# A change to a kernel

A Trainium2 kernel in raw Bass. Each change is traced through the code before it is run; then its result is given, and at the end why.

## The inputs

From the reference program:

~~~python
kernel_name = 'mk_seq_preln_d4_jaxref_r8_d91d40'
~~~

The reference program's inputs, by name, type and shape:

~~~text
L0_attn_x: float32 [4, 512, 128]
L0_attn_w_qkv: float32 [384, 128]
L0_attn_w_o: float32 [128, 128]
L0_ffn_q_node_w: float32 [15, 128]
L0_ffn_q_node_b: float32 [15]
L0_ffn_q_w1: float32 [16, 128, 64]
L0_ffn_q_b1: float32 [16, 64]
L0_ffn_q_w2: float32 [16, 64, 128]
L0_ffn_q_b2: float32 [16, 128]
L0_ffn_k_node_w: float32 [15, 128]
L0_ffn_k_node_b: float32 [15]
L0_ffn_k_w1: float32 [16, 128, 64]
L0_ffn_k_b1: float32 [16, 64]
L0_ffn_k_w2: float32 [16, 64, 128]
L0_ffn_k_b2: float32 [16, 128]
L0_ffn_v_node_w: float32 [15, 128]
L0_ffn_v_node_b: float32 [15]
L0_ffn_v_w1: float32 [16, 128, 64]
L0_ffn_v_b1: float32 [16, 64]
L0_ffn_v_w2: float32 [16, 64, 128]
L0_ffn_v_b2: float32 [16, 128]
L1_attn_Wq: float32 [128, 128]
L1_attn_Wk: float32 [128, 128]
L1_attn_Wv: float32 [128, 128]
L1_attn_Wout: float32 [128, 128]
L1_attn_bout: float32 [128]
L1_ffn_router_w: float32 [128, 16]
L1_ffn_router_b: float32 [16]
L1_ffn_w_gate: float32 [16, 128, 176]
L1_ffn_w_up: float32 [16, 128, 176]
L1_ffn_w_down: float32 [16, 176, 128]
L1_ffn_sw_gate: float32 [128, 176]
L1_ffn_sw_up: float32 [128, 176]
L1_ffn_sw_down: float32 [176, 128]
L2_attn_in_proj_w: float32 [256, 128]
L2_attn_conv_w: float32 [128, 1, 4]
L2_attn_conv_b: float32 [128]
L2_attn_x_proj_w: float32 [33, 128]
L2_attn_dt_proj_w: float32 [128, 1]
L2_attn_dt_proj_b: float32 [128]
L2_attn_A_log: float32 [128, 16]
L2_attn_out_proj_w: float32 [128, 128]
L2_ffn_Wg: float32 [128, 8]
L2_ffn_W1: float32 [8, 128, 256]
L2_ffn_W2: float32 [8, 128, 256]
L2_ffn_W3: float32 [8, 256, 128]
L3_attn_W_in: float32 [128, 128]
L3_attn_b_in: float32 [128]
L3_attn_W_gx: float32 [128, 128]
L3_attn_b_gx: float32 [128]
L3_attn_W_ga: float32 [128, 128]
L3_attn_b_ga: float32 [128]
L3_attn_a_param: float32 [128]
L3_attn_W_out: float32 [128, 128]
L3_attn_b_out: float32 [128]
L3_ffn_weight: float32 [8, 128, 128]
L3_ffn_bias: float32 [8, 128]
L3_ffn_router_weight: float32 [8, 128]
L3_ffn_router_bias: float32 [8]
~~~

## The kernel

This version passes the check below. Parts that the changes do not touch are left out, as marked.

~~~python
from contextlib import ExitStack
import numpy as np
import concourse.bass as bass
from concourse import mybir
F32 = mybir.dt.float32
BF16 = mybir.dt.bfloat16
U32 = mybir.dt.uint32
ALU = mybir.AluOpType
ACT = mybir.ActivationFunctionType
AX = mybir.AxisListType
P = 128
D = 128
NB, S = 4, 512
# ... lines 14 to 34 left out
NSTATE, DCONV = 16, 4
# ... lines 36 to 67 left out
    before = np.triu(np.ones((P, P), np.float32), 1)
# ... lines 69 to 74 left out
def build(nc, a, out):
    with ExitStack() as ctx:
# ... lines 77 to 80 left out
        def sem(name):
            if name not in held:
                held[name] = ctx.enter_context(nc.semaphore(name))
            return held[name]
# ... lines 85 to 88 left out
        sumrow, before, iota = sb("sumrow", [P, 4]), sb("before", [P, P], BF16), sb("iota", [P, 16])
# ... lines 90 to 122 left out
        a_neg = sb("a_neg", [P, NSTATE])
# ... lines 124 to 145 left out
        part_r, part_b = view(14336, S)[0:2 * NSTATE], view(14848, S // 2, BF16)[0:2 * NSTATE]
# ... lines 147 to 149 left out
        probsT0 = view(6656, TT * S).rearrange("p (k s) -> p k s", k=TT)
        gates = view(8704, S // 2, BF16)
        leaf = view(8960, S)
        token_sum, value_sum, attn0 = (sb(n, [P, NB]) for n in ("token_sum", "value_sum", "attn0"))
        expT = view(0, 4096).rearrange("p (r j s) -> p r j s", r=2, j=4)
        qparts = view(9856, 768, BF16).rearrange("p (i s) -> p i s", i=PARTS)
        kparts = view(10624, 768, BF16).rearrange("p (i s) -> p i s", i=PARTS)
        qrem, krem = view(11392, S), view(11904, S)
        vT1, vtok = view(6656, S), view(7168, S).rearrange("p (t h d) -> p t h d", t=TT, h=HEADS)
        headmax = view(7680, 2 * TT * 4).rearrange("p (r t j) -> p r t j", r=2, t=TT)
        maxrem = view(7712, 2 * TT * 4).rearrange("p (r t j) -> p r t j", r=2, t=TT)
        maxparts = view(7744, TT * PARTS * 4, BF16).rearrange("p (r t i j) -> p r t i j", r=2, t=TT, i=PARTS)
        sum_inv = view(7792, TT * 4).rearrange("p (t j) -> p t j", t=TT)
        max_rows = view(7808, S, BF16).rearrange("p (r s) -> p r s", r=2)
        head_raw, head_out = view(8320, S), view(8832, S)
        inv_rows = view(9344, S).rearrange("p (t j c) -> p t j c", t=TT, j=4)
        gact0 = view(0, 2 * S).rearrange("p (r s) -> p r s", r=2)
        prod0 = view(2048, 2 * S).rearrange("p (r s) -> p r s", r=2)
        hid0 = view(4096, 2 * S).rearrange("p (r s) -> p r s", r=2)
        def by_expert(at):
            return view(at, NT * E1).rearrange("p (t e) -> p t e", t=NT)
        def by_choice(n, dt=F32):
            return view(5632 + n * K1 * NT, K1 * NT, dt).rearrange("p (k t) -> p k t", k=K1)
        prob1, first1, second1, place_first, place_second = (by_expert(4096 + 256 * n) for n in range(5))
        top1 = view(5376, NT * 8).rearrange("p (t k) -> p t k", t=NT)
        top1_at = view(5504, NT * 8, U32).rearrange("p (t k) -> p t k", t=NT)
        expert_at, place, beyond, base, scatter_f, gather_f, pair_weight = (by_choice(n) for n in range(7))
        scatter_at, gather_at = by_choice(7, U32), by_choice(8, U32)
        peak1, sum1, sum1_inv = (view(5920 + NT * n, NT) for n in range(3))
        chosen1 = view(6016, NT * E1 // 2, BF16).rearrange("p (t e) -> p t e", t=NT)
        h_rows = view(6208, NT * D).rearrange("p (t d) -> p t d", t=NT)
        gathered = view(6208, 2 * NT * D).rearrange("p (t k d) -> p t k d", t=NT, k=K1)
        shared_act0, shared_act1, shared_hid0, shared_hid1 = (view(8256 + S * n, S) for n in range(4))
        x_in = view(10304, 2 * PT * D).rearrange("p (r t d) -> p r t d", r=2, t=PT)
        xT_in = view(11584, 2 * P).rearrange("p (r t) -> p r t", r=2)
        gate_act = view(11840, 2 * F1).rearrange("p (r f) -> p r f", r=2)
        hid_rows = view(12192, 4 * P).rearrange("p (r f) -> p r f", r=2)
        hidT = view(0, 4 * P).rearrange("p (r f t) -> p r f t", r=2, f=2)
        y_rows = view(512, 2 * PT * D).rearrange("p (r t d) -> p r t d", r=2, t=PT)
        zeros = view(10240, 2560)
        def batches(at):
            return view(at, NB * S).rearrange("p (b s) -> p b s", b=NB)
        def ring(at, n):
# ... lines 193 to 200 stand in the diff
        weight_parts = view(6208, NT * KSTACK // 2, BF16).rearrange("p (t n) -> p t n", t=NT)
        sel3 = batches(8192)
        RP = 4
        picked = ring(512, RP)
        q_bounce = nc.dram_tensor("q_bounce", [HEADS, PARTS, DH, S], BF16, kind="Internal").ap()
        k_bounce = nc.dram_tensor("k_bounce", [HEADS, PARTS, DH, S], BF16, kind="Internal").ap()
        expert_in = nc.dram_tensor("expert_in", [E1 * CAP, D], F32, kind="Internal").ap()
        expert_out = nc.dram_tensor("expert_out", [E1 * CAP, D], F32, kind="Internal").ap()
        x_ready, ln_done = sem("x_ready"), sem("ln_done")
        GTILES = 4 * TT
        STACKS, BOUNCES = 16 * PARTS * (1 + PARTS), 16 * 2 * PARTS
        stacked, max_stacked = ([sem(f"{n}{g}") for g in range(GROUPS)] for n in ("stacked", "max_stacked"))
        PAIR_LOADS = 16 * 5
        gathered_sem, x_loaded, y_stored = ([sem(f"{n}{g}") for g in range(m)] for n, m in
                                            (("gathered", NB), ("x_loaded", 2), ("y_stored", 2)))
        ATTN0, FFN0, ATTN1, FFN1, ATTN2, FFN2, ATTN3, FFN3 = range(8)
        def x_before(stage):
            return NB * (stage + 1)
        def outs_before(stage):
            return NB * (FFN0, FFN1, ATTN2, ATTN3).index(stage)
        setup = sem("setup")
        SETUP = ("eye_b", "hid1", "logits1", "chosen1", "places1", "dt_rep", "a_neg", "xpad", "parts2", "gap2", "apar", "apar_8",
                 "apar_16", "parts3")
        def run_tiles(engine, steps):
            per = 2 * PT
            def turn_of(u, begin):
                for c in range(per):
                    for k, step in enumerate(steps):
                        if step is None:
                            continue
                        if c >= k:
                            step(u, c - k, per * u + c - k, begin)
                        elif not begin:
                            step(u - 1, per + c - k, per * (u - 1) + per + c - k, False)
            turn_of(0, True)
            with engine.Fori(1, E1 // 4) as u:
                turn_of(u, False)
            last = E1 // 4 - 1
            for c in range(len(steps) - 1):
                for k, step in enumerate(steps):
                    if step is not None and k > c:
                        step(last, per + c - k, per * last + per + c - k, False)
        block = ctx.enter_context(nc.Block())
        @block.sync
        def _(sp):
# ... lines 246 to 290 left out
            load("attn2_loaded", a_neg[:], a["L2_attn_A_log"])
# ... lines 292 to 362 left out
            sp.wait_ge(sem("scattered"), 16 * K1 * NT)
            for q in range(2):
                load_tokens(q)
            for q in range(2, NPAIR + 2):
                if q < NPAIR:
                    sp.wait_ge(sem("xT1_ready"), PT * (q - 1))
                    load_tokens(q)
                    sp.wait_ge(sem("hid1_ready"), PT * (q - 1))
                    load_gate_up(q)
                sp.wait_ge(sem("y1_ready"), PT * (q - 1))
                if q < NPAIR:
                    load_down(q)
                sp.dma_start(pair_out[q - 2], y_rows[:, q % 2]).then_inc(y_stored[q % 2], 16)
            orr = out.rearrange("(t p) d -> p t d", p=P)
            for b in range(NB):
                sp.wait_ge(sem("out_rows"), b + 1)
                sp.dma_start(orr[:, b * TT:(b + 1) * TT, :], rows[:, b * TT:(b + 1) * TT, :]).then_inc(sem("stored"), 16)
            sp.wait_ge(sem("stored"), 16 * NB)
        @block.gpsimd
        def _(pool):
            clears = [(wraw, 0.0), (b2[:], 0.0), (node_b[:], 0.0), (eps[:], EPS), (one[:], 1.0), (woT[:], 0.0),
                      (zeros, 0.0), (shared_down[:], 0.0), (down_[:], 0.0), (v32[:], 0.0), (qstack[64:P, :, :], 0.0), (kstack[64:96, :, :], 0.0),
                      (kstack[96:P, :, :], 1.0), (wparts[:], 0.0), (ones_b[:], 1.0), (bias3[:], 0.0), (router1_row[:], 0.0),
                      (router3_row[:], 0.0)]
            assert len(clears) == N_CLEARED - 1
            for n, (t, value) in enumerate(clears):
                if n >= 1:
                    pool.wait_ge(sem("cleared"), n)
                pool.memset(t, value).then_inc(sem("cleared"), 1)
            pool.wait_ge(sem("cleared"), N_CLEARED - 1)
            pool.memset(v32[:, :, :, DH], 1.0).then_inc(sem("cleared"), 1)
            pool.wait_ge(setup, SETUP.index("places1") + 1)
            pool.wait_ge(sem("h_rows_ready"), NB)
            pool.wait_ge(sem("table_cleared"), 32)
            for t in range(NT):
                for k in range(K1):
                    nc.gpsimd.indirect_dma_start(
                        out=expert_in, out_offset=bass.IndirectOffsetOnAxis(ap=scatter_at[:, k, t:t + 1], axis=0),
                        in_=h_rows[:, t, :], in_offset=None, bounds_check=E1 * CAP - 1, oob_is_err=False).then_inc(sem("scattered"), 16)
            for r in range(2):
                pool.wait_ge(y_stored[r], 16 * (NPAIR // 2))
            for t in range(NT):
                for k in range(K1):
# ... lines 406 to 420 stand in the diff
                return psum[:, n, 0:m]
            def mm(out_, w, r, start=True, stop=True, **kw):
                return nc.tensor.matmul(out_, w, r, start=start, stop=stop, **kw)
            def norm_steps(s):
                n = NB * s
                def subtract_mean(b):
                    pe.wait_ge(x_ready, n + b + 1)
                    if b >= 2:
                        pe.wait_ge(sem("ln_squared"), n + b - 1)
                    mm(bank(b % 2), center[:], x[:, b, :]).then_inc(sem("ln_centered"), 1)
                def variance(b):
                    pe.wait_ge(sem("ln_squared"), n + b + 1)
                    if b >= 2:
                        pe.wait_ge(sem("ln_std"), n + b - 1)
                    for t in range(TT):
                        m = mm(psum[:, 2 + b % 2, t:t + 1], squares[:, b % 2, t * P:(t + 1) * P], mean[:, 0:1],
                               skip_group_check=True)
                    m.then_inc(sem("ln_var"), 1)
                def spread_rstd(b):
                    pe.wait_ge(sem("ln_diag"), n + b + 1)
                    if b >= 2:
                        pe.wait_ge(ln_done, n + b - 1)
                    mm(bank(4 + b % 2), ones[:], diag[:, b % 2, :]).then_inc(sem("ln_spread"), 1)
                return subtract_mean, variance, spread_rstd
            def center_one(s, b, at):
                n = NB * s
                pe.wait_ge(x_ready, n + b + 1)
                if b >= 1:
                    pe.wait_ge(ln_done, n + b)
                mm(bank(at), center[:], x[:, b, :]).then_inc(sem("ln_centered"), 1)
            def variance_one(s, b, at):
                pe.wait_ge(sem("ln_squared"), NB * s + b + 1)
                for t in range(TT):
                    m = mm(psum[:, at, t:t + 1], squares_one[:, t * P:(t + 1) * P], mean[:, 0:1], skip_group_check=True)
                m.then_inc(sem("ln_var"), 1)
            def spread_one(s, b, at):
                pe.wait_ge(sem("ln_diag"), NB * s + b + 1)
                mm(bank(at), ones[:], diag_one).then_inc(sem("ln_spread"), 1)
            def layer_norm(s, beside={}):
                subtract_mean, variance, spread_rstd = norm_steps(s)
                if s == 0:
                    pe.wait_ge(sem("ln_consts"), 48)
                    pe.wait_ge(x_ready, NB)
# ... lines 464 to 509 left out
            def out_of(b, i):
                f, c = divmod(i, HCH)
# ... lines 512 to 529 left out
            def hidden_chunk(b, i):
                f, c = divmod(i, HCH)
# ... lines 532 to 597 left out
            def score_for_max(b, g, i, first, ring=2):
                j, t = divmod(i, TT)
# ... lines 600 to 602 left out
                if i >= ring or not first:
                    pe.wait_ge(sem("maxed"), n * GTILES + i - ring + 1)
                mm(bank(i % ring), qstack[0:96, 4 * g + j, t * P:(t + 1) * P], kstack[0:96, 4 * g + j, :]).then_inc(sem("scores1"), 1)
# ... lines 606 to 612 left out
            def score(b, g, i, first):
                kt, j = divmod(i, 4)
# ... lines 615 to 653 left out
            def attend_batch(b, first, last):
                for g in range(GROUPS):
# ... lines 656 to 658 left out
                    for kt in range(TT):
                        for j in range(4):
# ... lines 661 to 666 left out
                            elif j == 1 and not begin:
# ... lines 668 to 765 left out
            def tile(c):
                p, j = divmod(c, PT)
# ... lines 768 to 810 left out
                for t in range(TT):
                    m = nc.tensor.transpose(psum[:, 6 + b % 2, t * P:(t + 1) * P], gathered[:, b * TT + t, 0, :], eye[:])
                m.then_inc(sem("batch_out"), 1)
            def project_in(b):
                pe.wait_ge(ln_done, NB * ATTN2 + b + 1)
                mm(bank(b % 2), wT[:, WX2, :], h[:, b, :])
                mm(bank(2 + b % 2), wT[:, WZ2, :], h[:, b, :]).then_inc(sem("proj2_done"), 1)
            def convolve(b):
                pe.wait_ge(sem("xin_ready"), b + 1)
                if b >= 2:
                    pe.wait_ge(sem("xconv_ready"), b - 1)
                for k in range(DCONV):
                    m = mm(bank(4 + b % 2), conv_diag[:, k, :], xpad[:, b, k:k + S], k == 0, k == DCONV - 1)
                m.then_inc(sem("conv_ready"), 1)
            def state_inputs(b):
                pe.wait_ge(sem("xconv_ready"), b + 1)
                mm(bank(2 + b % 2), wT[:, WSSM, :], xconv[:, b, :])
                mm(bank(4 + b % 2), dt_rep[:], xconv[:, b, :]).then_inc(sem("ssm_done"), 1)
            turn_back(0)
            for b in range(NB + 1):
                if b < NB:
                    subtract_mean(b)
                if b >= 1:
                    project_in(b - 1)
                    convolve(b - 1)
                if b + 1 < NB:
                    turn_back(b + 1)
                if b < NB:
                    if b >= 2:
                        pe.wait_ge(sem("bc_parts"), b - 1)
                    variance(b)
                if b >= 1:
                    state_inputs(b - 1)
                if b < NB:
                    spread_rstd(b)
            pe.wait_ge(sem("bc_parts"), NB)
            def add_state(b, n):
                pe.wait_ge(sem("read_ready"), b * NSTATE + n + 1)
                mm(bank(6), eye[:], read[:, n % 2, :], n == 0, n == NSTATE - 1).then_inc(sem("y_added"), 1)
            def project_out(b):
                pe.wait_ge(sem("ygate_ready"), b + 1)
                mm(bank(7), wT[:, WOUT2, :], ygate[:]).then_inc(sem("batch_out"), 1)
            def spread_b(b, n):
                mm(bank(n % 2), pick[:, n, :], wparts[:, b, :]).then_inc(sem("b_done"), 1)
# ... lines 855 to 861 stand in the diff
                    mm(bank(2 + n % RC), pick[:, NSTATE + n, :], wparts[:, b, :]).then_inc(sem("c_done"), 1)
                    if n == RC and not begin:
                        project_out(b - 1)
                    if n >= RC:
                        add_state(b, n - RC)
                    elif not begin:
                        add_state(b - 1, NSTATE + n - RC)
            spread_b(0, 0)
            spread_b(0, 1)
            for b in range(NB):
                states(b, b == 0, b == NB - 1)
            for n in range(NSTATE - RC, NSTATE):
                add_state(NB - 1, n)
            project_out(NB - 1)
            stage_norm(FFN2)
            pe.wait_ge(sem("ffn2_loaded"), 64)
            score_tokens(wg2[:], E2, 6)
            NC = 2 * E2
            def up2(b, i):
                e, k = divmod(i, 2)
                s0 = 2 * (i % 2)
                mm(bank(s0), w1_2[:, e, k * P:(k + 1) * P], h[:, b, :])
                mm(bank(s0 + 1), w2_2[:, e, k * P:(k + 1) * P], h[:, b, :]).then_inc(sem("up2_done"), 1)
            for i in range(2):
                up2(0, i)
            turn_weights(1, 4)
            def down2(b, i):
                e, k = divmod(i, 2)
                pe.wait_ge(sem("hid2_ready"), b * NC + i + 1)
                m = mm(bank(7), w3_2[:, e, k, :], hid0[:, i % 2, :], i == 0, i == NC - 1)
                m.then_inc(sem("down2_done"), 1)
            def experts2(b, begin):
                for i in range(NC):
                    e, k = divmod(i, 2)
                    if i >= 2 or not begin:
                        pe.wait_ge(sem("gact2_ready"), b * NC + i - 1)
                        pe.wait_ge(sem("prod2_ready"), b * NC + i - 1)
                        up2(b, i)
                    if k == 0:
                        if e >= 2 or not begin:
                            pe.wait_ge(sem("hid2_ready"), b * NC + 2 * (e - 1))
                        mm(bank(4 + e % 2), pick[:, e, :], wparts[:, b, :]).then_inc(sem("weights_spread"), 1)
                    if i == 1 and not begin:
                        pe.wait_ge(x_ready, x_before(FFN2) + b)
                    if i >= 1:
                        down2(b, i - 1)
                    elif not begin:
# ... lines 909 to 933 left out
            def experts3(b, begin):
                for e in range(E3):
# ... lines 936 to 944 left out
                    elif not begin:
# ... lines 946 to 957 left out
        def _(act):
            def bank(n, m=S):
                return psum[:, n, 0:m]
            def f(out_, in_, func, **kw):
                return nc.scalar.activation(out_, in_, func, **kw)
            def center_and_square(n, b):
# ... lines 964 to 966 left out
                f(centered[:, b, :], bank(b % 2), ACT.Copy)
# ... lines 968 to 971 left out
            def center_and_square_one(s, b, at):
                act.wait_ge(sem("ln_centered"), NB * s + b + 1)
                f(centered_one, bank(at), ACT.Copy)
# ... lines 975 to 986 left out
            for k in range(3):
                act.wait_ge(sem("w_turned"), k + 1)
                f(wT[:, 4 * k:4 * k + 4, :], bank(4 + k).rearrange("p (n d) -> p n d", n=4), ACT.Copy).then_inc(sem("wT_ready"), 1)
            layer_norm(ATTN0)
            act.wait_ge(sem("attn0_mm"), 1)
            f(value_sum[:], psum[:, 0, 0:NB], ACT.Copy).then_inc(sem("attn0_out"), 1)
            act.wait_ge(sem("attn0_mm"), 2)
            f(attn0[:], psum[:, 1, 0:NB], ACT.Copy).then_inc(sem("attn0_out"), 1)
# ... lines 995 to 997 left out
            def trees(b, last):
# ... lines 999 to 1001 left out
                for i in range(0, n_hid, 2):
                    t, c = divmod(i, HCH)
# ... lines 1004 to 1009 left out
                    if i in (HCH + 2, 2 * HCH + 2):
                        act.wait_ge(sem("tree_out"), b * 3 + t)
                        f((qT0, kT0)[t - 1], bank(2 + t), ACT.Copy).then_inc(sem("qkv0_ready"), 1)
# ... lines 1013 to 1015 left out
                f(v0, bank(5), ACT.Copy).then_inc(sem("qkv0_ready"), 1)
                def copy_turned(t):
                    act.wait_ge(sem("probs_turned0"), b * TT + t + 1)
                    f(probsT0[:, :, t * P:(t + 1) * P], bank((2, 6)[t % 2]).rearrange("p (k q) -> p k q", k=TT),
                      ACT.Copy).then_inc(sem("probsT0"), 1)
                for t in range(TT):
# ... lines 1022 to 1024 left out
                    f(probs0[:, t % 2, :], bank(t % 2), ACT.Exp, bias=small[:, 1, t:t + 1], scale=SCALE0,
# ... lines 1026 to 1032 left out
            def copy_vT(b):
                act.wait_ge(sem("qkv1_done"), 3 * b + 3)
                f(vT1, bank(6), ACT.Copy).then_inc(sem("vT_ready"), 1)
            def copy_max_rows(b, g):
# ... lines 1037 to 1040 left out
                f(max_rows[0:4 * PARTS, g % 2, :], psum[0:4 * PARTS, 6, :], ACT.Copy).then_inc(sem("max_rows_ready"), 1)
            def copy_heads(b, g):
# ... lines 1043 to 1046 left out
                f(head_raw, bank(4), ACT.Copy).then_inc(sem("head_raw_ready"), 1)
            def exp_batch(b, first, last):
                for g in range(GROUPS):
                    n = GROUPS * b + g
                    begin = first and g == 0
                    for kt in range(TT):
                        for j in range(4):
# ... lines 1054 to 1057 left out
                            f(expT[:, kt % 2, j, :], bank(2 + i % 2), ACT.Exp).then_inc(sem("exp1"), 1)
# ... lines 1059 to 1075 left out
            f(prob1, prob1, ACT.Exp).then_inc(sem("act_setup"), 1)
            for b in range(NB):
                act.wait_ge(sem("h_turned"), b + 1)
                f(h_rows[:, b * TT:(b + 1) * TT, :], bank(1 + b % 2).rearrange("p (t d) -> p t d", t=TT),
                  ACT.Copy).then_inc(sem("h_rows_ready"), 1)
# ... lines 1081 to 1086 left out
            def copy_in(u, c, n, begin):
                act.wait_ge(sem("x1_turned"), n + 1)
                if c >= 2 or not begin:
                    act.wait_ge(sem("up1_done"), n - 1)
                f(xT_in[:, c % 2, :], psum[:, c % 2, 0:P], ACT.Copy).then_inc(sem("xT1_ready"), 1)
            def gate(u, c, n, begin):
                act.wait_ge(sem("up1_done"), n + 1)
                if c >= 2 or not begin:
                    act.wait_ge(sem("hid1_ready"), n - 1)
                f(gate_act[:, c % 2, :], psum[:, 2 + c % 2, 0:F1], ACT.Silu).then_inc(sem("gate1_ready"), 1)
            def copy_out(u, c, n, begin):
                r = c // PT
                act.wait_ge(sem("y1_done"), n + 1)
                if c % PT == 0 and not begin:
                    act.wait_ge(y_stored[r], 16 * u)
                f(y_rows[:, r, c % PT, :], psum[:, 6 + c % 2, 0:D], ACT.Copy).then_inc(sem("y1_ready"), 1)
            run_tiles(act, (copy_in, gate, None, copy_out))
            act.wait_ge(sem("attn2_loaded"), 80)
            f(a_neg[:], a_neg[:], ACT.Exp).then_inc(sem("act_setup"), 1)
            act.wait_ge(setup, SETUP.index("a_neg") + 1)
            def conv_silu(b):
                act.wait_ge(sem("conv_ready"), b + 1)
                f(xconv[:, b, :], bank(4 + b % 2), ACT.Silu, bias=conv_b[:]).then_inc(sem("xconv_ready"), 1)
            def softplus(b):
                n = 3 * b
                for i in range(2):
                    act.wait_ge(sem("dtv_ready"), b + i + 1)
                    f(dtl[:, b + i, :], dtv[:, b + i, :], ACT.Abs).then_inc(sem("dtl_step"), 1)
                for i in range(2):
                    act.wait_ge(sem("dtl_step"), n + i + 1)
                    f(dtl[:, b + i, :], dtl[:, b + i, :], ACT.Exp, scale=-1.0).then_inc(sem("dtl_step"), 1)
                for i in range(2):
                    act.wait_ge(sem("dtl_step"), n + 2 + i + 1)
                    f(dtl[:, b + i, :], dtl[:, b + i, :], ACT.Ln, bias=one[:]).then_inc(sem("dtl_step"), 1)
            for b in range(NB + 1):
                if b < NB:
                    center_and_square(NB * ATTN2, b)
                if b >= 1:
                    act.wait_ge(sem("proj2_done"), b)
                    f(xpad[:, b - 1, DCONV - 1:], bank((b - 1) % 2), ACT.Copy).then_inc(sem("xin_ready"), 1)
                    f(zgate[:, b - 1, :], bank(2 + (b - 1) % 2), ACT.Silu).then_inc(sem("zgate_ready"), 1)
                    conv_silu(b - 1)
                if b < NB:
                    deviation(NB * ATTN2, b)
                if b == NB - 1:
# ... lines 1132 to 1155 stand in the diff
                    if k == 2:
                        f(sel3[0:E3, b, :], psum[0:E3, at + b, :], ACT.Copy)
                    f(wparts[:, b, :], psum[0:KSTACK, at + b, :], ACT.Copy).then_inc(sem("route_parts"), 1)
            layer_norm(FFN2)
            act.wait_ge(setup, SETUP.index("gap2") + 1)
            f(sum1, peak1, ACT.Exp).then_inc(sem("act_setup"), 1)
            copy_parts(1, 4)
            NC = 2 * E2
            with act.Fori(0, NB) as b:
                for i in range(NC):
                    act.wait_ge(sem("up2_done"), b * NC + i + 1)
                    if i >= 2:
                        act.wait_ge(sem("prod2_ready"), b * NC + i - 1)
                    f(gact0[:, i % 2, :], bank(2 * (i % 2)), ACT.Silu).then_inc(sem("gact2_ready"), 1)
            layer_norm(ATTN3)
            act.wait_ge(sem("attn3_loaded"), 16 * 9)
            f(a_par[:, 1:2], a_par[:, 0:1], ACT.Abs).then_inc(sem("act_setup"), 1)
            act.wait_ge(sem("act_setup"), 4)
            f(a_par[:, 1:2], a_par[:, 1:2], ACT.Exp, scale=-1.0).then_inc(sem("act_setup"), 1)
            act.wait_ge(sem("act_setup"), 5)
            f(a_par[:, 1:2], a_par[:, 1:2], ACT.Ln, bias=one[:]).then_inc(sem("act_setup"), 1)
            act.wait_ge(setup, SETUP.index("apar_16") + 1)
            for b in range(NB):
                act.wait_ge(sem("proj3_done"), b + 1)
                f(xw[:, b, :], bank(b), ACT.Identity, bias=b_3[:, W_IN:W_IN + 1]).then_inc(sem("xw_ready"), 1)
            for b in range(NB):
                act.wait_ge(sem("proj3_done"), NB + b + 1)
                f(gx[:, b, :], bank(4 + b % 2), ACT.Sigmoid, bias=b_3[:, W_GX:W_GX + 1]).then_inc(sem("gx_ready"), 1)
                f(ga[:, b, :], bank(6 + b % 2), ACT.Sigmoid, bias=b_3[:, W_GA:W_GA + 1]).then_inc(sem("ga_ready"), 1)
            for b in range(NB):
                act.wait_ge(sem("ga_ready"), b + 1)
                f(dec[:, b, :], ga[:, b, :], ACT.Exp, scale=a_par[:, 2:3])
                f(drv[:, b, :], ga[:, b, :], ACT.Exp, scale=a_par[:, 3:4]).then_inc(sem("drv_step"), 1)
            for b in range(NB):
                act.wait_ge(sem("drv_step"), b + 1)
                f(drv[:, b, :], drv[:, b, :], ACT.Sqrt, scale=-1.0, bias=one[:]).then_inc(sem("drv_ready"), 1)
            layer_norm(FFN3)
            copy_parts(2, 1)
            for b in range(NB):
                act.wait_ge(sem("x_turned"), NB + b + 1)
                f(rows[:, b * TT:(b + 1) * TT, :], bank(b).rearrange("p (t d) -> p t d", t=TT), ACT.Copy).then_inc(sem("out_rows"), 1)
        @block.vector
        def _(dve):
            v = nc.vector
            def bank(n, m=S):
                return psum[:, n, 0:m]
# ... lines 1202 to 1215 left out
            def spread_factors(n, b):
# ... lines 1217 to 1221 left out
                for t in range(TT):
                    m = v.tensor_scalar(diag[:, b % 2, t * P:(t + 1) * P], eye[:], ln_rstd_t[:, b, t:t + 1], None, ALU.mult)
                m.then_inc(sem("ln_diag"), 1)
            def normalize(n, b):
                dve.wait_ge(sem("ln_spread"), n + b + 1)
                v.tensor_tensor(h[:, b, :], centered[:, b, :], bank(4 + b % 2), ALU.mult).then_inc(ln_done, 1)
# ... lines 1228 to 1236 left out
            def spread_factors_one(s, b):
# ... lines 1238 to 1241 left out
                for t in range(TT):
                    m = v.tensor_scalar(diag_one[:, t * P:(t + 1) * P], eye[:], ln_rstd_t[:, b, t:t + 1], None, ALU.mult)
                m.then_inc(sem("ln_diag"), 1)
            def normalize_one(s, b, at):
                dve.wait_ge(sem("ln_spread"), NB * s + b + 1)
                v.tensor_tensor(h[:, b, :], centered_one, bank(at), ALU.mult).then_inc(ln_done, 1)
# ... lines 1248 to 1262 left out
            def cut(b, tag, src, scale, parts, rem):
                st = Steps(tag + "_step", b, PARTS)
                st.did(v.tensor_scalar(parts(0), src, scale, None, ALU.mult))
                st.then(lambda: v.scalar_tensor_tensor(rem, src, scale, parts(0), ALU.mult, ALU.subtract))
# ... lines 1267 to 1291 left out
            def relu(b, i):
                t, c = divmod(i, HCH)
# ... lines 1294 to 1297 left out
            def trees(b, last):
# ... lines 1299 to 1309 left out
                for t in range(TT):
# ... lines 1311 to 1313 left out
                    v.tensor_scalar(small[:, 1, t:t + 1], small[:, 0, t:t + 1], -SCALE0, None, ALU.mult).then_inc(sem("shift0"), 1)
# ... lines 1315 to 1319 left out
                    v.tensor_scalar(probs0[:, t % 2, :], probs0[:, t % 2, :], small[:, 3, t:t + 1], None, ALU.mult).then_inc(sem("probs0"), 1)
# ... lines 1321 to 1340 left out
            def maximum(b, g, i, ring=2):
                j, t = divmod(i, TT)
                dve.wait_ge(sem("scores1"), (GROUPS * b + g) * GTILES + i + 1)
                v.reduce_max(headmax[:, g % 2, t, j:j + 1], bank(i % ring), AX.X).then_inc(sem("maxed"), 1)
# ... lines 1345 to 1356 left out
            def divide_heads(b, g):
# ... lines 1358 to 1361 left out
                v.tensor_tensor(head_out, head_raw, bank(5), ALU.mult).then_inc(sem("head_out_ready"), 1)
# ... lines 1363 to 1446 left out
            st.then(lambda: v.tensor_tensor(prob1, prob1, each(sum1_inv, E1), ALU.mult))
# ... lines 1448 to 1454 left out
            for k in range(K1):
                st.did(v.tensor_tensor(pair_weight[:, k, :], top1[:, :, k], sum1_inv, ALU.mult))
            st.did(v.tensor_scalar(base, expert_at, float(CAP), None, ALU.mult))
            def shared_products(b):
                for n, (src, gates_, dst, rr) in enumerate(((5, shared_act0, shared_hid0, slice(0, P)),
# ... lines 1460 to 1464 left out
                    m = v.tensor_tensor(dst[rr], psum[rr, src, :], gates_[rr], ALU.mult)
# ... lines 1466 to 1471 left out
            for oh, dst in ((first1, place_first), (second1, place_second)):
                st.did(v.tensor_tensor(dst, scores1, oh, ALU.mult))
# ... lines 1474 to 1478 left out
            st.did(v.scalar_tensor_tensor(pair_weight, place, float(CAP), pair_weight, ALU.is_lt, ALU.mult))
            st.did(v.tensor_tensor(scatter_f, place, base, ALU.add))
            st.then(lambda: v.scalar_tensor_tensor(scatter_f, beyond, SKIP, scatter_f, ALU.mult, ALU.add))
# ... lines 1482 to 1488 left out
            def hidden_rows(u, c, n, begin):
# ... lines 1490 to 1492 left out
                v.tensor_tensor(hid_rows[:, c % 2, 0:F1], psum[:, 2 + c % 2, F1:2 * F1], gate_act[:, c % 2, :],
                                ALU.mult).then_inc(sem("hid1_ready"), 1)
# ... lines 1495 to 1500 left out
            def combine(b):
                dve.wait_ge(gathered_sem[b], 16 * K1 * TT)
                for t in range(b * TT, (b + 1) * TT):
                    m = v.tensor_scalar(gathered[:, t, 0, :], gathered[:, t, 0, :], pair_weight[:, 0, t:t + 1], None, ALU.mult)
                m.then_inc(sem("max_step"), 1)
                dve.wait_ge(sem("max_step"), NB * GROUPS * PARTS + b + 1)
                for t in range(b * TT, (b + 1) * TT):
                    m = v.scalar_tensor_tensor(gathered[:, t, 0, :], gathered[:, t, 1, :], pair_weight[:, 1, t:t + 1],
                                               gathered[:, t, 0, :], ALU.mult, ALU.add)
                m.then_inc(sem("combined"), 1)
            def add_routed(b):
                dve.wait_ge(sem("batch_out"), b + outs_before(FFN1) + 1)
                add_to_x(b, 6 + b % 2)
            dve.wait_ge(sem("wT_ready"), 3)
            v.tensor_scalar(dt_rep[:], ones[:], wT[:, WSSM, 2 * NSTATE:2 * NSTATE + 1], None, ALU.mult).then_inc(setup, 1)
            dve.wait_ge(sem("act_setup"), 2)
            v.tensor_scalar(a_neg[:], a_neg[:], -1.0, None, ALU.mult).then_inc(setup, 1)
            for k in range(DCONV):
                v.tensor_scalar(conv_diag[:, k, :], eye[:], conv_w[:, k:k + 1], None, ALU.mult)
            v.memset(xpad[:, :, 0:DCONV - 1], 0.0).then_inc(setup, 1)
            def state_inputs(b):
                dve.wait_ge(sem("ssm_done"), b + 1)
                v.tensor_scalar(dtv[:, b, :], bank(4 + b % 2), dt_w[:], dt_b[:], ALU.mult, ALU.add).then_inc(sem("dtv_ready"), 1)
                bcp = psum[0:2 * NSTATE, 2 + b % 2, :]
                st = Steps("k_step", b, 4, NB * PARTS)
                st.did(v.tensor_copy(wparts[0:32, b, :], bcp))
                st.then(lambda: v.tensor_tensor(part_r, bcp, wparts[0:32, b, :], ALU.subtract))
                st.then(lambda: v.tensor_copy(part_b, part_r))
                st.then(lambda: v.tensor_copy(wparts[32:64, b, :], part_b))
                st.end()
                v.tensor_tensor(wparts[64:96, b, :], part_r, part_b, ALU.subtract).then_inc(sem("bc_parts"), 1)
            combine(0)
            add_routed(0)
            def steps_taken(b):
                for i in range(2):
                    dve.wait_ge(sem("dtl_step"), 3 * b + 4 + i + 1)
                    dve.wait_ge(sem("dtv_ready"), b + i + 1)
                    v.scalar_tensor_tensor(dt[:, b + i, :], dtv[:, b + i, :], 0.0, dtl[:, b + i, :], ALU.max,
                                           ALU.add).then_inc(sem("dt_ready"), 1)
                for i in range(2):
                    dve.wait_ge(sem("dt_ready"), b + i + 1)
                    v.tensor_tensor(dtx[:, b + i, :], dt[:, b + i, :], xconv[:, b + i, :], ALU.mult).then_inc(sem("dtx_ready"), 1)
            for b in range(NB + 2):
                if b >= 2:
                    state_inputs(b - 2)
                if b + 1 < NB:
                    combine(b + 1)
                if b < NB:
                    spread_factors(NB * ATTN2, b)
                if b + 1 < NB:
                    add_routed(b + 1)
                if b < NB:
                    normalize(NB * ATTN2, b)
# ... lines 1554 to 1566 stand in the diff
                dve.wait_ge(sem("c_done"), i + 1)
                if n >= 2 or not begin:
                    dve.wait_ge(sem("y_added"), i - 1)
                dve.wait_ge(sem("scanned"), i + 1)
                v.tensor_tensor(read[:, n % 2, :], bank(2 + n % RC), state[:, n % RB, :], ALU.mult).then_inc(sem("read_ready"), 1)
            def gate_batch(b, begin):
                dve.wait_ge(sem("y_added"), b * NSTATE + NSTATE)
                dve.wait_ge(sem("zgate_ready"), NB)
                v.tensor_tensor(ygate[:], bank(6), zgate[:, b, :], ALU.mult).then_inc(sem("ygate_ready"), 1)
            def add_batch(b):
                dve.wait_ge(sem("batch_out"), b + outs_before(ATTN2) + 1)
# ... lines 1578 to 1591 stand in the diff
            add_batch(NB - 1)
            layer_norm(FFN2)
            NC = 2 * E2
            dve.wait_ge(ln_done, NB * FFN2 + NB)
            v.memset(weight_parts, 0.0).then_inc(setup, 1)
            dve.wait_ge(sem("route_scored"), 2)
            st = Steps("q_step", 0, R2_STEPS, Q_STEPS + R1_STEPS)
            two_best(st, psum[:, 6, 0:NT * E2].rearrange("p (t e) -> p t e", t=NT), E2)
            v.tensor_tensor(peak1, top1[:, :, 1], top1[:, :, 0], ALU.subtract).then_inc(setup, 1)
            dve.wait_ge(sem("act_setup"), 3)
            st.did(v.tensor_scalar(sum1_inv, sum1, 1.0, None, ALU.add))
            st.then(lambda: v.reciprocal(pair_weight[:, 0, :], sum1_inv))
            st.then(lambda: v.tensor_tensor(pair_weight[:, 1, :], sum1, pair_weight[:, 0, :], ALU.mult))
            st.wait()
            for k, one_hot in enumerate((first1, second1)):
                st.did(v.tensor_tensor(one_hot[:, :, 0:E2], one_hot[:, :, 0:E2], each(pair_weight[:, k, :], E2), ALU.mult))
            st.then(lambda: v.tensor_tensor(weight2, first1[:, :, 0:E2], second1[:, :, 0:E2], ALU.add))
            dve.wait_ge(setup, SETUP.index("parts2") + 1)
            st.then(lambda: v.tensor_copy(weight_parts[:, :, 0:E2], weight2))
            st.then(lambda: v.tensor_tensor(weight_rem, weight2, weight_parts[:, :, 0:E2], ALU.subtract))
            st.then(lambda: v.tensor_copy(weight_parts[:, :, 32:32 + E2], weight_rem))
            st.wait()
            st.end()
            v.tensor_tensor(weight_parts[:, :, 64:64 + E2], weight_rem, weight_parts[:, :, 32:32 + E2],
                            ALU.subtract).then_inc(sem("route_weights"), 1)
            with dve.Fori(0, NB) as b:
                for i in range(NC):
                    e, k = divmod(i, 2)
                    s0, r = 2 * (i % 2), i % 2
                    dve.wait_ge(sem("gact2_ready"), b * NC + i + 1)
                    v.tensor_tensor(prod0[:, r, :], bank(s0 + 1), gact0[:, r, :], ALU.mult).then_inc(sem("prod2_ready"), 1)
                    dve.wait_ge(sem("weights_spread"), b * E2 + e + 1)
                    if i >= 2:
                        dve.wait_ge(sem("down2_done"), b * NC + i - 1)
                    dve.wait_ge(sem("prod2_ready"), b * NC + i + 1)
                    v.tensor_tensor(hid0[:, r, :], bank(4 + e % 2), prod0[:, r, :], ALU.mult).then_inc(sem("hid2_ready"), 1)
                dve.wait_ge(sem("down2_done"), b * NC + NC)
                add_to_x(b, 7)
            layer_norm(ATTN3)
            dve.wait_ge(sem("act_setup"), 6)
            v.scalar_tensor_tensor(a_par[:, 1:2], a_par[:, 0:1], 0.0, a_par[:, 1:2], ALU.max, ALU.add).then_inc(setup, 1)
            dve.wait_ge(setup, SETUP.index("apar") + 1)
            v.tensor_scalar(a_par[:, 2:3], a_par[:, 1:2], -8.0, None, ALU.mult).then_inc(setup, 1)
            v.tensor_scalar(a_par[:, 3:4], a_par[:, 1:2], -16.0, None, ALU.mult).then_inc(setup, 1)
            for b in range(NB):
                dve.wait_ge(sem("gx_ready"), b + 1)
                v.tensor_tensor(gx[:, b, :], gx[:, b, :], xw[:, b, :], ALU.mult).then_inc(sem("max_step"), 1)
            for b in range(NB):
                dve.wait_ge(sem("max_step"), MAX_STEPS + NB)
                dve.wait_ge(sem("drv_ready"), b + 1)
                v.tensor_tensor(gx[:, b, :], gx[:, b, :], drv[:, b, :], ALU.mult).then_inc(sem("max_step"), 1)
                dve.wait_ge(sem("max_step"), MAX_STEPS + NB + b + 1)
                v.tensor_tensor_scan(st3[:, b, :], dec[:, b, :], gx[:, b, :], 0.0, ALU.mult, ALU.add).then_inc(sem("state3_ready"), 1)
# ... lines 1645 to 1659 left out
            def pick_experts(b, begin):
                for e in range(E3):
# ... lines 1662 to 1664 left out
                    v.tensor_tensor(picked[:, e % RP, :], h[:, b, :], bank(3 + e % RP), ALU.mult).then_inc(sem("picked_ready"), 1)
# ... lines 1666 to 1684 left out
~~~

## The check

Each version is built for the chip and then run in the instruction-level simulator with its race detector on. The run must end, and the outputs must be finite and agree with the reference within bounds. A version can fail by a data race, a semaphore race, a deadlock, NaN or inf, wrong values, a read of memory that it has not written, or a refusal by the build. The simulator fills memory that was never written with NaN and refuses most reads of bytes that still belong to an earlier tile. The race detector takes semaphore waits and drains, with what follows from them, as order. Queue order serves between TensorE's matmuls and transposes, except in the row-tile case below; on another engine it does not order a compute instruction's write after an earlier compute instruction's read, whatever the distance. It also counts as data races, when nothing orders them, two engines on one PSUM bank and 32-partition quadrant, reads included; two matmuls from different row tiles of one tiling mode into one bank and quadrant; and two Pool instructions in which different Q7 cores both read or both write the same 16 partitions, the cores being counted from each operand's start partition. A wait on an engine's compute instruction covers its earlier compute instructions. Most reads of SBUF or PSUM bytes last written under another tensor's name are refused, padding included.

## Change 1, to the kernel above

~~~diff
--- before.py
+++ after.py
@@ -193,8 +193,8 @@
             return view(at, n * S).rearrange("p (r s) -> p r s", r=n)
         dt, dtx, zgate = (batches(NB * S * n) for n in range(3))
         xconv, dtl, dtv = batches(6144), batches(10240), batches(12288)
-        RB, RC, RD = 4, 2, 2
-        drive, bcast_b, state = (ring(6144 + RB * S * n, RB) for n in range(3))
+        RB, RC = 4, 4
+        drive, decay, state = (ring(6144 + RB * S * n, RB) for n in range(3))
         read = ring(6144 + 3 * RB * S, 2)
         xw, gx, ga, dec, drv, st3 = (batches(NB * S * n) for n in range(6))
         weight2, weight_rem = (view(at, NT * E2).rearrange("p (t e) -> p t e", t=NT) for at in (5120, 5248))
@@ -406,15 +406,6 @@
                     nc.gpsimd.indirect_dma_start(
                         out=gathered[:, t, k, :], out_offset=None, in_=expert_out,
                         in_offset=bass.IndirectOffsetOnAxis(ap=gather_at[:, k, t:t + 1], axis=0)).then_inc(gathered_sem[t // TT], 16)
-            def drive_states(b, begin):
-                for n in range(NSTATE):
-                    pool.wait_ge(sem("b_spread"), b * NSTATE + n + 1)
-                    if n >= RB or not begin:
-                        pool.wait_ge(sem("scanned"), b * NSTATE + n - RB + 1)
-                    nc.gpsimd.tensor_tensor(drive[:, n % RB, :], dtx[:, b, :], bcast_b[:, n % RB, :], ALU.mult).then_inc(sem("drive_ready"), 1)
-            pool.wait_ge(sem("dtx_ready"), NB)
-            for b in range(NB):
-                drive_states(b, b == 0)
         @block.tensor
         def _(pe):
             def bank(n, m=S):
@@ -855,7 +846,7 @@
             def states(b, begin, last):
                 for n in range(NSTATE):
                     if n + 2 < NSTATE or not last:
-                        pe.wait_ge(sem("b_spread"), b * NSTATE + n + 1)
+                        pe.wait_ge(sem("drive_ready"), b * NSTATE + n + 1)
                         spread_b(*((b, n + 2) if n + 2 < NSTATE else (b + 1, n + 2 - NSTATE)))
                     if n >= RC or not begin:
                         pe.wait_ge(sem("read_ready"), b * NSTATE + n - RC + 1)
@@ -1132,24 +1123,13 @@
                     softplus(0)
             softplus(NB - 2)
             act.wait_ge(sem("dtx_ready"), NB)
-            def take_b(b, n, begin):
-                act.wait_ge(sem("b_done"), b * NSTATE + n + 1)
-                if n >= RB or not begin:
-                    act.wait_ge(sem("drive_ready"), b * NSTATE + n - RB + 1)
-                f(bcast_b[:, n % RB, :], bank(n % 2), ACT.Copy).then_inc(sem("b_spread"), 1)
-            def states(b, begin, last):
+            def decays(b, begin):
                 for n in range(NSTATE):
-                    if n + 2 < NSTATE:
-                        take_b(b, n + 2, begin)
-                    elif not last:
-                        take_b(b + 1, n + 2 - NSTATE, False)
-                    if n >= RD or not begin:
-                        act.wait_ge(sem("scanned"), b * NSTATE + n - RD + 1)
-                    f(bank(4 + n % RD), dt[:, b, :], ACT.Exp, scale=a_neg[:, n:n + 1]).then_inc(sem("decay_ready"), 1)
-            take_b(0, 0, True)
-            take_b(0, 1, True)
-            for b in range(NB):
-                states(b, b == 0, b == NB - 1)
+                    if n >= RB or not begin:
+                        act.wait_ge(sem("scanned"), b * NSTATE + n - RB + 1)
+                    f(decay[:, n % RB, :], dt[:, b, :], ACT.Exp, scale=a_neg[:, n:n + 1]).then_inc(sem("decay_ready"), 1)
+            for b in range(NB):
+                decays(b, b == 0)
             def copy_parts(k, at):
                 for b in range(NB):
                     act.wait_ge(sem("route_weights_turned"), NB * (k - 1) + b + 1)
@@ -1554,13 +1534,17 @@
                 if b == NB:
                     steps_taken(0)
             steps_taken(NB - 2)
+            def drive_in(b, n):
+                i = b * NSTATE + n
+                dve.wait_ge(sem("b_done"), i + 1)
+                v.tensor_tensor(drive[:, n % RB, :], bank(n % 2), dtx[:, b, :], ALU.mult).then_inc(sem("drive_ready"), 1)
             def scan(b, n, begin):
                 i = b * NSTATE + n
                 dve.wait_ge(sem("decay_ready"), i + 1)
                 dve.wait_ge(sem("drive_ready"), i + 1)
                 if n >= RB or not begin:
                     dve.wait_ge(sem("read_ready"), i - RB + 1)
-                v.tensor_tensor_scan(state[:, n % RB, :], bank(4 + n % RD), drive[:, n % RB, :], 0.0,
+                v.tensor_tensor_scan(state[:, n % RB, :], decay[:, n % RB, :], drive[:, n % RB, :], 0.0,
                                      ALU.mult, ALU.add).then_inc(sem("scanned"), 1)
             def read_state(b, n, begin):
                 i = b * NSTATE + n
@@ -1578,14 +1562,19 @@
                 add_to_x(b, 7)
             def states(b, begin):
                 for n in range(NSTATE + 1):
-                    if n == 2 and not begin:
+                    if n == RC - 1 and not begin:
                         gate_batch(b - 1, False)
                     if n < NSTATE:
+                        if n + 1 < NSTATE:
+                            drive_in(b, n + 1)
+                        elif b + 1 < NB:
+                            drive_in(b + 1, 0)
                         scan(b, n, begin)
                     if n >= 1:
                         read_state(b, n - 1, begin)
                     if n == 2 * RC and not begin:
                         add_batch(b - 1)
+            drive_in(0, 0)
             for b in range(NB):
                 states(b, b == 0)
             gate_batch(NB - 1, False)
~~~

### Trace

1. Hunks in order.
   - Hunk 1: `RB, RC, RD = 4, 2, 2` becomes `RB, RC = 4, 4`. The ring at words 8192..10240 is renamed from `bcast_b` to `decay`.
   - Hunk 2: Pool loses `drive_states`, with its waits on `b_spread`, `scanned` and `dtx_ready`.
   - Hunk 3: PE gates `spread_b` on `drive_ready` instead of `b_spread`. With RC = 4 the C broadcasts use banks 2..5, and `add_state` lags by four.
   - Hunk 4: ACT loses `take_b` and its waits on `b_done` and `drive_ready`. The Exp now goes to SBUF `decay`, gated by `scanned`.
   - Hunk 5: DVE gains `drive_in`, which reads bank n%2 and `dtx` and writes `drive`. The scan reads `decay`.
   - Hunk 6: `gate_batch` moves to n == RC-1 = 3, `add_batch` to n == 8, and `drive_in` runs one state ahead of the scan.

2. Layout. With S = 512 and RB = 4, `drive` is words 6144..8192, `decay` 8192..10240, `state` 10240..12288 and `read` 12288..13312. All extents equal the former ones, so no space is added. Under these lie `xconv` (6144), the tail of `gathered` (6208 up to 10304, with NT = 16), `dtl` (10240) and `dtv` (12288). Each overlay needs an ordering check.

3. Operand legality. `drive_in` has one PSUM input, `bank(n % 2)`, and one SBUF input, `dtx`. The Trainium skill's PSUM page allows a VectorE instruction one PSUM tensor input. The scan now has two SBUF inputs, both full views starting at partition 0, so the different-quadrant hang does not apply. All are F32. Legal.

4. Does `drive_in(0,0)` overwrite `xconv[0]` while an earlier DVE read is open? DVE queue order does not serve. The wait is `b_done` 1, from PE `spread_b(0,0)`, which follows `pe.wait_ge(sem("bc_parts"), NB)`. The fourth `bc_parts` comes from `state_inputs(3)`, at DVE loop b = 5. `steps_taken(0)` ran at b = 4 and made `dtx[0]` and `dtx[1]`, so both reads of `xconv[0..1]` and both writes of `dtx` are covered. PE's own reads of `xconv` precede `b_done`. Slots 0 and 1 are ordered.

5. Slots 2 and 3 lie on `xconv[2]` and `xconv[3]`, read in `steps_taken(NB - 2)` after `bc_parts` 4. `drive_in(0,2)` waits `b_done` 3. PE issues that spread at n = 0 after `drive_ready` 1, which is `drive_in(0,0)`, issued after `steps_taken(2)`. A wait on that instruction covers the earlier ones. Slot 3 waits `b_done` 4, behind `drive_ready` 2. The same path orders the later reads of `dtx[2]` and `dtx[3]`.

6. Ring reuse inside `drive`: can `drive_in` at global index j overwrite a slot that scan j-4 still reads? Its only wait is `b_done` j+1. PE issues spread j at step j-2 after `drive_ready` j-1, which is `drive_in(j-2)`. DVE order per trip n is drive_in n+1, scan n, read n-1, so `drive_in(j-2)` sits in trip j-3, after scan j-4.
   - j = 4: `drive_ready` 3 is drive_in 2 in trip 1, after scan 0.
   - j = 17, over a batch edge: `drive_ready` 16 is drive_in 15 in trip 14, after scan 13.
   - j = 19: drive_in 17 in trip 0 of the next batch, after scan 15.
   - j = 63: drive_in 61, after scan 59.

   The margin is exactly zero, yet the order exists each time.

7. Banks 0 and 1: PE writes spread n+2 into the bank of n after `drive_ready` n+1, and that `drive_in` was the bank's reader. ACT no longer touches them. The first use follows `bc_parts` 4, behind `ssm_done` 4 and `xconv_ready` 4. ACT's copy of bank 1 to `xpad` precedes that `conv_silu`. Ordered.

8. Banks 4 and 5 now take C broadcasts. In the first batch, n = 0..3 have no `read_ready` wait. Earlier users are `conv_silu` on ACT (PE waited `xconv_ready` 4) and DVE's `dtv` and normalize reads, all issued before the fourth `bc_parts`. DVE's reads of `bcp` in banks 2 and 3 also precede that increment. ACT's `zgate` reads precede its `conv_silu`. For n = 4, PE waits `read_ready` 1, and bank 2's reader was read 0. In general C m waits `read_ready` m-3, which is read m-4 of the same bank. ACT's Exp no longer writes PSUM, so no collision remains there.

9. `decay`: ACT's first write waits only `dtx_ready` NB. Does it clear `gathered`? DVE's last `dtx` follows `combine(3)` and `add_routed(3)`, and the latter waits `batch_out` from PE's transposes. Both engines' reads are thus covered. `dt` is complete by the same wait. For index i >= 4, ACT waits `scanned` i-3, which is scan i-4, the slot's reader. The scan waits `decay_ready` i+1. Closed by those two waits.

10. `state` over `dtl` and `read` over `dtv`: scan 0 waits `drive_ready` 1, which covers all of `steps_taken`, and `decay_ready` 1, which covers ACT's softplus. Later scans wait `read_ready` i-3. Read i waits `scanned` i+1, and `y_added` i-1 keeps the two `read` slots. The accesses are ordered.

11. Deadlock: DVE read i needs add_state i-2, which PE does at step i+2 because the lag is now 4. That step needs `drive_ready` i+3, or drive_in i+2, and DVE issues it in trip i+1 just before read i. First case, read 2 in trip 3: PE step 4 needs `drive_ready` 5, and drive_in 4 is issued in the same trip. That drive_in needs spread 4, at PE step 2, behind `drive_ready` 3. No cycle.

12. Batch edge: in trip 3 of batch b, `gate_batch(b-1)` needs `y_added` 16b. PE makes add_state(b-1,15) at n = 3, needing `drive_ready` 16b+4. drive_in(b,3) was issued in trip 2, and its spread sits at PE n = 1. Read (b,0) needs `y_added` 16b-1, from PE n = 2 behind drive_in(b,2), trip 1. Read (b,1) needs 16b, from PE n = 3 behind drive_in(b,3), trip 2. Both waits are met. PE's n = 4 runs `project_out(b-1)` after `ygate_ready`, before add_state(b,0) restarts bank 6, so the gate has read bank 6 first. `add_batch` at n = 8 follows `project_out` at n = 4, and the next gate and project come after it, so `ygate` and bank 7 are safe.

13. Tail: the last batch skips spreads for n = 14 and 15. After PE step 63 the loop runs `range(NSTATE - RC, NSTATE)`, add_states 60..63, each behind its own `read_ready`. Reads 62 and 63 need `y_added` 61 and 62, from tail add_states 60 and 61. `gate_batch(3)` needs 64. PE's `project_out(3)` waits that gate, so FFN2's PE work starts after every DVE read of banks 0..6. Each of `b_done`, `drive_ready` and `decay_ready` still has one incrementing engine and totals 64. No printed line still waits on `b_spread` or uses `RD`; the omitted lines are not visible.

14. Values: the drive is still dtx times the broadcast B, the decay is still exp(a_neg·dt), and accumulation start and stop stay at n = 0 and 15. The risk ranked first is the DVE-only reuse of `drive`, with no explicit wait on `scanned`. It closes through `pe.wait_ge(sem("drive_ready"), b * NSTATE + n + 1)` followed by `dve.wait_ge(sem("b_done"), i + 1)`. No fault was met, so the forecast is a pass.

Verdict before the run: it passes the check (chance of passing: 91 in 100).

### Result

The version deadlocked.

~~~text
DeadlockException: Deadlock detected!
simulate(): machine quiescent with 52 timeline(s) still parked — deadlock:
  core 0 I-3561: parked on SemWait { wait: SyncWait { sync_type: semaphore, id: 206, ant_name: Some("drive_ready"), wait_mode: sem_ge_imm, wait_value: Some(18), wait_reg: None }, receive_overhead_ns: 29 }
  core 0 I-471: parked on SemWait { wait: SyncWait { sync_type: semaphore, id: 141, ant_name: Some("out_rows"), wait_mode: sem_ge_imm, wait_value: Some(1), wait_reg: None }, receive_overhead_ns: 0 }
  core 0 I-5792: parked on SemWait { wait: SyncWait { sync_type: semaphore, id: 235, ant_name: Some("scanned"), wait_mode: sem_ge_imm, wait_value: Some(17), wait_reg: None }, receive_overhead_ns: 8 }
~~~

## Trying a fix

The printed part names three of 52 parked timelines. PE's `states` waits `drive_ready` 18, so `drive_in(1,1)` has not run; ACT's `decays` waits `scanned` 17, so scan (1,0) has not run either. DVE trips count 17 per batch. Trip 16 issues no `drive_in`, only `read_state(0,15)`, which waits `y_added` 14. With RC = 4, that is `add_state(0,13)` at PE b = 1, n = 1, behind `drive_ready` 18. `drive_in(1,1)` comes only in the following trip, so the wait is circular. Step 11's trip i+1 fails at i = 15. The line at fault is `if n < NSTATE:` over the added `drive_in` calls. A repair must issue `drive_in(b+1,1)` before that read. Moving it into trip 16 keeps RC = 4 and both `read` slots protected.

~~~diff
--- before.py
+++ after.py
@@ -1565,9 +1565,10 @@
                     if n == RC - 1 and not begin:
                         gate_batch(b - 1, False)
+                    if n + 1 < NSTATE:
+                        if n >= 1 or begin:
+                            drive_in(b, n + 1)
+                    elif b + 1 < NB:
+                        drive_in(b + 1, n + 1 - NSTATE)
                     if n < NSTATE:
-                        if n + 1 < NSTATE:
-                            drive_in(b, n + 1)
-                        elif b + 1 < NB:
-                            drive_in(b + 1, 0)
                         scan(b, n, begin)
                     if n >= 1:
~~~

Trip 16 now makes `drive_ready` 18 before `read_state(0,15)`; its `b_done` 18 comes from PE n = 15, behind `drive_ready` 16, hence after scan 13, which last read that slot. `drive_ready` still totals 64. `drive_in(1,2)` and `drive_in(1,3)` need spreads from PE n = 0 and 1, both reachable, and the gate at n = 3 gets `y_added` 16. The last batch issues none extra. The remaining risk is an overlay race that the deadlock hid. Chance of passing: 90 in 100.

The patched version passed the check.

The run confirms that issuing `drive_in(b + 1, 1)` before `read_state(b, 15)` ends the cycle, with no race shown behind it; the patched version was not run on a chip. The try's "must" is too wide: with `RC` = 2, `add_state(0,13)` would fall at TensorE step 15, behind `drive_in(0,15)`. The patch cures the fault, adds no wait and keeps the whole change. It gives up only that read's earlier place in VectorE's queue. Another place to mend is the read: moved into the next batch's trip 0, it would follow the drive.

## Why change 1 failed

The rule is that a wait cannot be met if what it needs depends, directly or through other engines, on work queued behind it on the same in-order engine. The code decides the case. The Trainium skill's PSUM page makes VectorE's queue strict FIFO and lets TensorE's matmuls complete in program order, so a chip would hang too (not run).

Before the change Pool made the drives, ScalarE raised `b_spread`, and `RC` = 2 put `add_state` 13 at step 15, so the extra trip held back nothing that its read needed.

The trace in hindsight. Step 11 went wrong. It derived the right dependence, read i needing drive_in i+2, then closed it with "DVE issues it in trip i+1 just before read i" after trying only read 2.

Step 6 had stated the same pattern, "drive_in n+1, scan n, read n-1", for every trip, although trip 16 holds only a read. Its own example, drive_in 17 in trip 0 of the next batch, was right and contradicts step 11 at i = 15. Its slot-reuse conclusion still stands, and in the patched version too, since scan 15 precedes that drive in both.

Step 12 visited the edge but, of the reads, tested only (b,0) and (b,1), skipping read (b-1,15) in the extra trip. Writing the VectorE order there, drive 16, scan 15, read 14, read 15, drive 17, and setting it against TensorE step 17 would have shown the cycle.

To carry over. When a producer that runs ahead is moved onto an in-order queue whose per-batch loop has an extra draining trip, write out that queue's order across the batch edge and check the last consumer's wait against the producer issued after it. A deeper lag such as `RC` from 2 to 4 moves which step that wait needs.
